# A change to a kernel

A Trainium2 kernel in raw Bass. Each change is traced through the code before it is run; then its result is given, and at the end why.

## The inputs

From the reference program:

~~~python
kernel_name = 'mk_cond_seq_d4_seqx_r4_b946c6'
~~~

The reference program's inputs, by name, type and shape:

~~~text
x: float32 [4, 512, 256]
cond_1024: float32 [4, 256]
L0_cond_norm1_w: float32 [256]
L0_cond_film1_w: float32 [256, 512]
L0_cond_film1_b: float32 [512]
L0_cond_q_w: float32 [256, 256]
L0_cond_q_b: float32 [256]
L0_cond_k_w: float32 [256, 256]
L0_cond_k_b: float32 [256]
L0_cond_v_w: float32 [256, 256]
L0_cond_v_b: float32 [256]
L0_cond_proj_w: float32 [256, 256]
L0_cond_proj_b: float32 [256]
L0_cond_norm2_w: float32 [256]
L0_cond_film2_w: float32 [256, 512]
L0_cond_film2_b: float32 [512]
L0_cond_mlp_w1: float32 [256, 1024]
L0_cond_mlp_b1: float32 [1024]
L0_cond_mlp_w2: float32 [1024, 256]
L0_cond_mlp_b2: float32 [256]
L1_cond_mat_qkv_w: float32 [768, 256]
L1_cond_q_bias: float32 [256]
L1_cond_v_bias: float32 [256]
L1_cond_scale_mul: float32 [1, 16, 1, 1]
L1_cond_proj_w: float32 [256, 256]
L1_cond_proj_b: float32 [256]
L1_cond_ada_w: float32 [1536, 256]
L1_cond_ada_b: float32 [1536]
L1_cond_fc1_w: float32 [1024, 256]
L1_cond_fc1_b: float32 [1024]
L1_cond_fc2_w: float32 [256, 1024]
L1_cond_fc2_b: float32 [256]
L2_cond_Wqkv: float32 [256, 768]
L2_cond_bqkv: float32 [768]
L2_cond_Wproj: float32 [256, 256]
L2_cond_bproj: float32 [256]
L2_cond_W1: float32 [256, 1024]
L2_cond_b1: float32 [1024]
L2_cond_W2: float32 [1024, 256]
L2_cond_b2: float32 [256]
L2_cond_Wt: float32 [256, 1536]
L2_cond_bt: float32 [1536]
L2_cond_g1: float32 [256]
L2_cond_be1: float32 [256]
L2_cond_g2: float32 [256]
L2_cond_be2: float32 [256]
L3_cond_ln_g: float32 [256]
L3_cond_ln_b: float32 [256]
L3_cond_Wg: float32 [256, 256]
L3_cond_bg: float32 [256]
L3_cond_Wb: float32 [256, 256]
L3_cond_bb: float32 [256]
L3_cond_Wqkv: float32 [768, 256]
L3_cond_bqkv: float32 [768]
L3_cond_Wp: float32 [256, 256]
L3_cond_bp: float32 [256]
L3_cond_W1: float32 [1024, 256]
L3_cond_b1: float32 [1024]
L3_cond_W2: float32 [256, 1024]
L3_cond_b2: float32 [256]
~~~

## The kernel

This version passes the check below. Parts that the changes do not touch are left out, as marked.

~~~python
from contextlib import ExitStack
import concourse.bass as bass
from concourse import mybir
F32 = mybir.dt.float32
F32R = mybir.dt.float32r
ALU = mybir.AluOpType
ACT = mybir.ActivationFunctionType
AX_X = mybir.AxisListType.X
LAYERS, BATCH, TOK, DIM, HID = 4, 4, 512, 256, 1024
HEADS, HD = 16, 16
P = 128
CH = DIM // P
TT = TOK // P
MT = HID // P
UNITS = HEADS // 4
JOBS = LAYERS * BATCH
TICKS = UNITS * TT
STAT, NORM = 6, 8
LEAD = 6
RING = 4
SBANKS = 3
PROBS = 8
BLK = 64
KS = 3 * HD
EPS = (1e-6, 1e-6, 1e-5, 1e-5)
SCALE = (DIM ** -0.5, 1.0, HD ** -0.5, 1.0)
C_Q, C_K, C_V, C_B1, C_MB, C_G, C_BE, N_COL = 0, 2, 4, 6, 14, 22, 26, 30
R_PB, R_FB, R_LB, POST_ROWS = 0, DIM, 2 * DIM, 3 * DIM
GATE_ROWS = 2 * DIM
LAYER_ROWS = POST_ROWS + GATE_ROWS
R_QK, R_SM, HEAD_ROWS = 0, 2 * DIM, 2 * DIM + HEADS
def layer(j):
    return j // BATCH
def batch(j):
    return j % BATCH
def multi(j):
    return layer(j) > 0
def prep(j):
    at = {t: [] for t in range(TICKS)}
    if j >= JOBS:
        return at
    at[0] += [("hT1", j, c) for c in range(CH)]
    if layer(j) == 1:
        at[2] += [("qktok", j, 0), ("qktok", j, 1)]
        at[3] += [("qkss", j, 0), ("qktok", j, 2), ("qkss", j, 1)]
        at[4] += [("qktok", j, 3), ("qkss", j, 2)]
        at[5] += [("qkss", j, 3), ("qkroot", j, 0), ("v", j, 0)]
        at[6] += [("qkrs", j, 0), ("qknorm", j, 0), ("qknorm", j, 1), ("v", j, 1)]
        at[6] += [("qknorm", j, 2), ("qknorm", j, 3)]
        at[7] += [(x, j, i) for i in range(2) for x in "qk"] + [("stack", UNITS * j, 0)]
    else:
        at[2] += [("q", j, 0)]
        at[3] += [("k", j, 0)]
        at[4] += [("q", j, 1)]
        at[5] += [("k", j, 1)]
        at[6] += [("v", j, 0), ("stack", UNITS * j, 0)]
        at[7] += [("v", j, 1)]
    at[9] += [("stack", UNITS * j + 1, 0)]
    at[12] += [("stack", UNITS * j + 2, 0)]
    return at
def post(j):
    at = {t: [] for t in range(TICKS)}
    if multi(j):
        at[1] += [("oT1", j, c) for c in range(TT)]
        at[2] += [("oT2", j, c) for c in range(CH)]
        at[3] += [("proj", j, 0)]
        at[4] += [("proj", j, 1)]
        at[5] += [("stat2", j, 0)]
        at[6] += [("norm2", j, 0)]
    if layer(j) < LAYERS - 1:
        at[7] += [("hT2", j, c) for c in range(CH)]
        for m, t in enumerate((8, 8, 9, 9, 10, 10, 11, 11)):
            at[t] += [("fc1", j, m)]
        at[10] += [("gelu", j, 0)]
        at[12] += [("gelu", j, 1)]
        for t in range(TT):
            at[12 + t] += [("fc2", j, t)]
    else:
        for t in range(TT):
            at[7 + t] += [("final", j, t)]
            at[10 + t] += [("store", j, t)]
    return at
def spread(main, rest):
    out, n = [], 0
    for i, step in enumerate(main):
        out.append(step)
        upto = len(rest) * (i + 1) // len(main)
        out += rest[n:upto]
        n = upto
    return out + rest[n:]
def single_window(w):
    j, n = w - 1, w + 1
    hT2, fc1, fc2 = [], [], []
# ... lines 94 to 96 left out
        fc2 = [("fc2", j, t) for t in range(TT)]
# ... lines 98 to 105 left out
    av = [("av0", w, 0), ("av0", w, 1)]
    proj = [("proj", w, 0), ("proj", w, 1)]
# ... lines 108 to 129 left out
    steps[i:i] = [split[1], load[2]]
    steps += [split[2], ("vones", n, 0)] + av + [("qktok", n, 0), ("qktok", n, 1)] + proj
    steps += [("qkss", n, 0), ("qktok", n, 2), ("qkss", n, 1), ("qktok", n, 3), ("qkss", n, 2), ("qkss", n, 3)]
    steps += [("qkroot", n, 0), ("v", n, 0)] + stats + [("qkrs", n, 0), ("v", n, 1)] + fc2[:1]
    steps += [("qknorm", n, t) for t in range(TT)] + norms + [(x, n, i) for i in range(2) for x in "qk"]
    steps += [("stack", u, 0), ("stack", u + 1, 0), ("stack", u + 2, 0)] + fc2[1:]
    steps += [("max", u, i) for i in range(16)]
    steps += [("max", u + 1, i) for i in range(4)] + [("shift", u, 0)] + [("max", u + 1, i) for i in range(4, 8)]
    return steps
def multi_window(w):
    before, after = post(w - 1), prep(w + 1)
    plan, last = [], layer(w) == LAYERS - 1
    for t in range(TICKS):
        g, c = divmod(t, TT)
        rest = after[t] + before[t] if t in (2, 3) else before[t] + after[t]
        if w + 2 < JOBS and t in (STAT, NORM):
            rest.append(("stat1" if t == STAT else "norm1", w + 2, 0))
        if t == 0:
            rest = [("stack", UNITS * w + 3, 0)] + rest
# ... lines 149 to 157 left out
            if batch(w) == 2 and t in (10, 12, 14):
                rest.append(("split_qkv", n, (t - 10) // 2))
        if batch(w) == 1:
            if t == 1:
                rest.append(("split_wp", layer(w), 0))
            if t in (3, 5, 7, 9) and not last:
                rest.append(("split_w1", layer(w), (t - 3) // 2))
        v = t + LEAD
        u = UNITS * w + v // TT
        maxima = [("max", u, 4 * (v % TT) + n) for n in range(4)] if u < UNITS * JOBS else []
        shift = []
        if v % TT == 0 and UNITS * w + v // TT - 1 < UNITS * JOBS:
            if last:
                shift = [("shift", u - 1, 0)]
            else:
                rest = rest[:len(rest) // 2] + [("shift", u - 1, 0)] + rest[len(rest) // 2:]
        s = [("scores", UNITS * w + g, 4 * c + n) for n in range(4)]
        if t > 0:
            av = [("av", UNITS * w + (t - 1) // TT, (t - 1) % TT)]
        else:
            av = [("av", UNITS * w - 1, TT - 1)] if w > BATCH else []
        m = maxima
        if any(step[0] == "gelu" for step in rest):
            n = rest.index(next(step for step in rest if step[0] == "gelu")) + 1
            plan += s[:2] + m[:1] + shift + s[2:] + m[1:2] + rest[:n] + m[2:3] + av + m[3:] + rest[n:]
        else:
            plan += spread(m[:1] + s[:2] + shift + m[1:2] + av + m[2:3] + s[2:] + m[3:], rest)
        if t in (8, 10, 12) and batch(w) == 2 and not last:
            plan.append(("load_qkv", layer(w) + 1, (t - 8) // 2))
        if t == 15 and batch(w) == 0:
            plan.append(("load_wp", layer(w), 0))
            if not last:
                plan.append(("load_w2", layer(w), 0))
        if t in (1, 3, 5, 7) and batch(w) == 1 and not last:
            plan.append(("load_w1", layer(w), t // 2))
        if t == 15 and batch(w) == 1 and not last and mod_rows(layer(w) + 1) > 1:
# ... lines 194 to 199 left out
def mod_rows(l):
    return 2 if l < LAYERS - 1 else 1
def plan_steps():
    plan = [("load_mod", 0, 0)] + [("load_qkv", 0, n) for n in range(3)] + [("load_mod", 0, 1), ("load_wp", 0, 0)]
    plan += [("load_w1", 0, n) for n in range(4)] + [("load_w2", 0, 0), ("stat1", 0, 0), ("norm1", 0, 0)]
    plan += [("modrow", 0, 0), ("mod", 0, 0)] + [("split_qkv", 0, n) for n in range(3)]
    plan += [s for t in range(TICKS) for s in prep(0)[t] if s[0] not in ("stack", "v")]
    plan += [("load_mod", 1, 0), ("stat1", 1, 0), ("norm1", 1, 0)]
    for w in range(BATCH):
        steps = single_window(w)
        if w == 0:
            i = steps.index(("mod", 0, 1))
            steps[i:i] = [("headscale", 1, 0), ("load_gate", 1, 0)]
        if w in (1, 2):
            steps = [("modrow", 1, w - 1)] + steps + [("mod", 1, w - 1), ("load_mod", w, 2 - w)]
        plan += steps
        if w == 2:
            plan.append(("load_qkv", 1, 0))
    for w in range(BATCH, JOBS):
        plan += multi_window(w)
    plan.append(("av", UNITS * JOBS - 1, TT - 1))
    for steps in post(JOBS - 1).values():
        plan += steps
    return plan
PLAN = plan_steps()
RINGED = ("hT1", "v", "qktok", "q", "k", "max", "shift", "oT1", "oT2", "proj", "hT2", "fc1",
          "fc2", "gate", "modrow", "mod", "pT0", "av0")
NTH, USE, USES = {}, {}, []
_count = {}
for _s in PLAN:
    _count[_s[0]] = _count.get(_s[0], 0) + 1
    NTH[_s] = _count[_s[0]]
    if _s[0] in RINGED:
        USE[_s] = len(USES)
        USES.append(_s)
TMP_BEFORE, _last = {}, {}
for _s in PLAN:
    if _s[0] in ("proj", "fc2"):
        _tiles = (2 * _s[2], 2 * _s[2] + 1) if _s[0] == "proj" else (_s[2],)
        TMP_BEFORE[_s] = sorted({_last[t] for t in _tiles if t in _last})
        _last.update({t: _s for t in _tiles})
PIECES = [s for s in PLAN if s[0].startswith("split")]
CUTS = [s for s in PLAN if s[0] in ("hT1", "hT2", "oT2", "av0")]
def nth(kind, a, i=0):
    return NTH[(kind, a, i)]
def use(kind, a, i=0):
    return USE[(kind, a, i)] + 1
def cond_blocks_kernel(nc, x, cond, cols, rows, wqkv, wp, w1, w2, wmod, wgate, out):
    x_v = x.rearrange("b (t p) d -> p b t d", p=P)
    out_v = out.rearrange("b (t p) d -> p b t d", p=P)
    with ExitStack() as ctx:
        def sb(name, shape, dt=F32):
            return ctx.enter_context(nc.sbuf_tensor(name, shape, dt))
        def sem(name):
            return ctx.enter_context(nc.semaphore(name))
        X = sb("X", [P, BATCH * TT, DIM])
# ... lines 256 to 289 left out
        qh = sb("qh", [P, 2, TOK], F32R)
        ql = sb("ql", [P, 2, TOK], F32R)
        kh = sb("kh", [P, 2, TOK], F32R)
        kl = sb("kl", [P, 2, TOK], F32R)
        SQ = [sb(f"SQ{i}", [P, 2, TOK], F32R) for i in range(4)]
        SK = [sb(f"SK{i}", [P, 2, TOK], F32R) for i in range(4)]
        VW = HEADS * (HD + 1)
        V = [sb(f"V{i}", [P, TT, VW + 16]) for i in range(2)]
        probs = sb("probs", [P, PROBS, TOK])
# ... lines 299 to 306 left out
        rstd = sb("rstd", [P, 2, TT])
        mhalf = sb("mhalf", [P, TT])
        ss = sb("ss", [P, TT, 2 * HEADS])
        rs = sb("rs", [P, TT, 2 * HEADS])
        rcp = sb("rcp", [P, 2, HEADS])
        nm0 = sb("nm0", [P, TT])
        nb0 = sb("nb0", [P, TT])
        sum0 = sb("sum0", [P, TT])
        rc0 = sb("rc0", [P, TT])
        ST = [ctx.enter_context(nc.psum_tensor(f"ST{i}", [P, TOK], F32)) for i in range(SBANKS)]
        AVB = ctx.enter_context(nc.psum_tensor("AVB", [P, TOK], F32))
        ring = [ctx.enter_context(nc.psum_tensor(f"ring{i}", [P, TOK], F32)) for i in range(RING)]
        def bank(kind, a, i=0):
            return ring[USE[(kind, a, i)] % RING]
        kinds = sorted({s[0] for s in PLAN if not s[0].startswith("load") and s[0] not in ("stack", "store")})
        done = {k: sem("done_" + k) for k in kinds}
        pe_ring = sem("pe_ring")
        pe_scores = sem("pe_scores")
        pe_av = sem("pe_av")
        pe_s0 = sem("pe_s0")
        unit_out = sem("unit_out")
        hi_ready = sem("hi_ready")
        sq_ready = sem("sq_ready")
        hi_in = {k: sem("hi_" + k) for k in ("hT1", "hT2", "oT2", "av0")}
        w_hi = sem("w_hi")
        rstd1, rstd2 = sem("rstd1"), sem("rstd2")
        ss_ready = sem("ss_ready")
        nb_ready = sem("nb_ready")
        exp0 = sem("exp0")
        y1, y2 = sem("y1"), sem("y2")
# ... lines 337 to 349 left out
        gates_ready = sem("gates_ready")
        final_dve = sem("final_dve")
        first_in = [sem(f"first_in{n}") for n in range(sum(s[1] == 0 for s in PIECES))]
        def STACK_IN(u):
            return 16 * 12 * ((u - UNITS * BATCH) // 4 + 1)
        def SHIFT_IN(u):
            return 16 * 2 * ((u - UNITS * BATCH) // 2 + 1)
        def slot_free(eng, u):
            if u - 4 >= UNITS * BATCH:
                eng.wait_ge(pe_scores, nth("scores", u - 4, 4 * TT - 1))
        def unit_job(u):
            return u // UNITS
        def wcond(l):
            return condS if l in (1, 2) else condT
        parts_of = {"split_qkv": (wqkv_h, wqkv_l), "split_wp": (wp_h, wp_l), "split_w1": (w1_h, w1_l)}
        def piece(kind, a, i):
            if a == 0:
                return gT[:, PIECES.index((kind, a, i)), :].rearrange("p (c n) -> p c n", c=CH)
            return raw[:, :, :]
        def whole(act, kind, a, i):
            n = CUTS.index((kind, a, i))
            if n >= 2:
                act.wait_ge(done[CUTS[n - 2][0]], nth(*CUTS[n - 2]))
            return full[:, n % 2, :]
        block = ctx.enter_context(nc.Block())
        @block.sync
        def _(sp):
# ... lines 377 to 379 left out
            for kind, a, i in PLAN:
                if kind in ("load_qkv", "load_wp", "load_w1"):
# ... lines 382 to 386 left out
                    got = raw_in if a > 0 else first_in[n]
                    sp.dma_start(piece(*step), src.rearrange("(c p) n -> p c n", p=P)).then_inc(got, 16)
                    if kind == "load_wp":
                        if a > 0:
                            sp.wait_ge(y2, nth("fc2", a * BATCH - 1, TT - 1))
                        r = a * LAYER_ROWS
                        sp.dma_start(rowp[:, :], rows[r:r + POST_ROWS].partition_broadcast(P)).then_inc(in_rowp, 16)
# ... lines 394 to 399 left out
                elif kind == "load_w2":
                    if a > 0:
                        sp.wait_ge(pe_ring, use("fc2", a * BATCH - 1, TT - 1))
                    sp.dma_start(w2_s[:, :, :], w2[a].rearrange("(m p) n -> p m n", p=P)).then_inc(in_w2, 16)
                elif kind == "load_mod":
                    if a > 0 and i == 0:
                        sp.wait_ge(pe_ring, use("modrow", a - 1, mod_rows(a - 1) - 1 if a > 1 else 0))
                    elif a > 0:
                        sp.wait_ge(pe_ring, use("modrow", a, 0))
                    dst = wgate_s if (a, i) == (0, 1) else wmod_s
                    src = wmod[a, :, 2 * DIM * i:2 * DIM * (i + 1)]
                    sp.dma_start(dst[:, :, :], src.rearrange("(c p) n -> p c n", p=P)).then_inc(in_mod[i], 16)
                elif kind == "load_gate":
                    if a > 1:
                        sp.wait_ge(pe_ring, use("gate", a * BATCH - 1))
                        sp.wait_ge(done["gate"], nth("gate", a * BATCH - 1))
                    else:
                        sp.wait_ge(pe_ring, use("modrow", 0, 1))
                    sp.dma_start(wgate_s[:, :, :], wgate[a - 1].rearrange("(c p) n -> p c n", p=P)).then_inc(in_gate, 16)
                    r = a * LAYER_ROWS + POST_ROWS
# ... lines 420 to 432 left out
                elif kind == "shift":
                    sp.wait_ge(done["shift"], nth("shift", a))
                    for par in range(2):
                        d = SQ[a % 4][BLK * par + KS:BLK * par + KS + 1, :, :]
# ... lines 437 to 447 left out
                        sp.wait_ge(done["final"], nth("final", a, 0) + i // 2)
                    sp.dma_start(out_v[:, batch(a), i], tok2[:, i, :]).then_inc(out_sem, 16)
            sp.wait_ge(out_sem, 16 * BATCH * TT)
        @block.tensor
        def _(pe):
            def claim(kind, a, i):
                n = USE[(kind, a, i)]
                if n >= RING:
                    k, b, m = USES[n - RING]
                    pe.wait_ge({"proj": y1, "fc2": y2}.get(k, hi_in.get(k, done[k])), nth(k, b, m))
                return ring[n % RING]
            def product(out, stationary, moving, first, last):
                (sh, sl), (mh, ml) = stationary, moving
                pe.matmul(out, sh, mh, start=first, stop=False)
                pe.matmul(out, sh, ml, start=False, stop=False)
                return pe.matmul(out, sl, mh, start=False, stop=last)
            pe.wait_ge(const_ready, 1)
            for kind, a, i in PLAN:
                o = claim(kind, a, i) if kind in RINGED else None
# ... lines 467 to 478 left out
                elif kind == "mod":
                    pe.wait_ge(done["modrow"], nth("modrow", a, i))
                    for m in range(4):
                        mm = pe.transpose(o[:, BATCH * m:BATCH * (m + 1)], mrow[:, m * P:(m + 1) * P],
# ... lines 483 to 507 left out
                    if layer(a) == 1:
                        pe.wait_ge(done["qknorm"], nth("qknorm", a, TT - 1))
                        for t in range(TT):
                            mm = pe.transpose(o[:, t * P:(t + 1) * P], qk[:, t, off:off + P], ident[:, :])
                    else:
                        for c in range(CH):
                            mm = product(o[:, :], [w[:, c, off:off + P] for w in (wqkv_h, wqkv_l)],
                                         [h[:, c, :] for h in (hT_h, hT_l)], c == 0, c == CH - 1)
                elif kind == "max":
                    if i == 0:
                        pe.wait_ge(stacked[a % 4], STACK_IN(a))
                    n, c = i % 4, i // 4
                    r = BLK * (n % 2)
                    mm = pe.matmul(o[:, :], SQ[a % 4][r:r + KS, n // 2, c * P:(c + 1) * P],
                                   SK[a % 4][r:r + KS, n // 2, :], start=True, stop=True)
                elif kind == "shift":
                    pe.wait_ge(done["max"], nth("max", a, 15))
                    mm = pe.transpose(o[0:16, 0:P], m16[:, a % 2, :], ident[:, :])
                elif kind == "scores":
                    t, c, n = nth("scores", a, i) - 1, i // 4, i % 4
                    if i == 0:
                        pe.wait_ge(shifted[a % 2], SHIFT_IN(a))
                    if t >= SBANKS:
                        pe.wait_ge(done["scores"], t + 1 - SBANKS)
                    else:
                        pe.wait_ge(exp0, BATCH * TT)
                    r = BLK * (n % 2)
                    mm = pe.matmul(ST[t % SBANKS][:, :], SK[a % 4][r:r + KS + 1, n // 2, c * P:(c + 1) * P],
                                   SQ[a % 4][r:r + KS + 1, n // 2, :], start=True, stop=True)
                    mm.then_inc(pe_scores, 1)
                    continue
                elif kind == "av":
                    j, g = divmod(a, UNITS)
                    t = nth("av", a, i) - 1
                    if i == 0:
                        pe.wait_ge(done["v"], nth("v", j, 1))
                        if t > 0:
                            pe.wait_ge(unit_out, t // TT)
                    for n in range(4):
                        pe.wait_ge(done["scores"], 4 * t + n + 1)
                        h = 4 * g + n
                        mm = pe.matmul(AVB[32 * n:32 * n + 32, :], V[j % 2][:, i, (HD + 1) * h:(HD + 1) * h + 32],
                                       probs[:, (4 * t + n) % PROBS, :],
                                       start=(i == 0), stop=(i == TT - 1))
                    mm.then_inc(pe_av, 1)
                    continue
                elif kind == "scores0":
                    t = nth("scores0", a, i) - 1
                    if i == 0:
                        pe.wait_ge(done["q"], nth("q", a, 1))
                        pe.wait_ge(done["k"], nth("k", a, 1))
                    if t >= SBANKS:
                        pe.wait_ge(exp0, t + 1 - SBANKS)
                    for c in range(CH):
                        mm = product(ST[t % SBANKS][:, :], [x[:, c, i * P:(i + 1) * P] for x in (qh, ql)],
                                     [x[:, c, :] for x in (kh, kl)], c == 0, c == CH - 1)
                    mm.then_inc(pe_s0, 1)
                    continue
                elif kind == "pT0":
                    pe.wait_ge(done["soft0"], nth("soft0", a, i))
                    for t in range(TT):
                        mm = pe.transpose(o[:, t * P:(t + 1) * P], probs[:, i, t * P:(t + 1) * P], ident[:, :])
                elif kind == "av0":
                    pe.wait_ge(done["pT0"], nth("pT0", a, TT - 1))
                    pe.wait_ge(done["v"], nth("v", a, 1))
                    for t in range(TT):
                        mm = pe.matmul(o[:, :], V[a % 2][:, t, i * P:(i + 1) * P], oU[:, t, :],
# ... lines 575 to 583 left out
                elif kind == "proj":
                    if multi(a):
                        pe.wait_ge(done["oT2"], nth("oT2", a, CH - 1))
                    else:
                        pe.wait_ge(done["av0"], nth("av0", a, 1))
                    pe.wait_ge(done["split_wp"], nth("split_wp", layer(a)))
                    for t in range(2):
# ... lines 591 to 601 left out
                elif kind == "fc2":
                    pe.wait_ge(in_w2, 16 * (layer(a) + 1))
                    for m in range(MT):
                        if m % (MT // 2) == 0:
                            pe.wait_ge(done["gelu"], nth("gelu", a, m // (MT // 2)))
                        mm = pe.matmul(o[:, 0:DIM], gT[:, m, i * P:(i + 1) * P], w2_s[:, m, :],
                                       start=(m == 0), stop=(m == MT - 1))
                if mm is not None:
                    mm.then_inc(pe_ring, 1)
        @block.scalar
        def _(act):
            act.wait_ge(cond_in, 16)
            act.activation(condE[:, :, :], condT[:, :, :], ACT.Exp, scale=-1.0).then_inc(e_ready, 1)
            act.wait_ge(cols_in, 16)
            for kind, a, i in PLAN:
                if kind.startswith("split"):
                    hi = parts_of[kind][0]
                    n = PIECES.index((kind, a, i))
                    got = first_in[n] if a == 0 else raw_in
                    act.wait_ge(got, 16 if a == 0 else 16 * (n + 1 - len(first_in)))
                    if a > 0:
                        last = {"split_qkv": ("v", a * BATCH - 1, 1), "split_wp": ("proj", a * BATCH - 1, 1),
                                "split_w1": ("fc1", a * BATCH - 1, MT - 1)}[kind]
                        act.wait_ge(pe_ring, use(*last))
                    act.activation(hi[:, :, DIM * i:DIM * (i + 1)], piece(kind, a, i), ACT.Copy).then_inc(w_hi, 1)
                elif kind == "headscale":
                    act.wait_ge(clip_ready, 1)
                    act.activation(smrow[:, :], smrow[:, :], ACT.Exp).then_inc(done[kind], 1)
                elif kind == "modrow":
                    act.wait_ge(pe_ring, use(kind, a, i))
                    if i > 0 or a > 0:
                        act.wait_ge(pe_ring, use("mod", a, 0) if i > 0 else use("mod", a - 1, mod_rows(a - 1) - 1))
                    act.activation(mrow[:, :], bank(kind, a, i)[0:BATCH, :], ACT.Copy
                                   ).then_inc(done[kind], 1)
                elif kind in ("hT1", "hT2"):
                    l, b, second = layer(a), batch(a), kind == "hT2"
                    act.wait_ge(pe_ring, use(kind, a, i))
                    act.wait_ge(done["mod"], nth("mod", l, min(int(second), mod_rows(l) - 1)))
                    n = 2 * second + i
                    if not second and a > 0 and i == 0:
                        act.wait_ge(pe_ring, use("v", a - 1, 1))
                    if second and i == 0:
                        act.wait_ge(pe_ring, use("proj", a, 1))
                        if a > 0:
                            act.wait_ge(pe_ring, use("fc1", a - 1, MT - 1))
                    hi = postT_h if second else hT_h
                    for dst in (whole(act, kind, a, i), hi[:, i, :]):
                        ins = act.activation(dst, bank(kind, a, i)[:, :], ACT.Identity,
                                             bias=modb[:, l % 2, n, b:b + 1], scale=mods[:, l % 2, n, b:b + 1])
                    ins.then_inc(hi_in[kind], 1)
                elif kind == "v":
                    act.wait_ge(pe_ring, use(kind, a, i))
                    if i == 0 and a >= 2:
                        if multi(a - 2):
                            act.wait_ge(pe_av, nth("av", UNITS * (a - 1) - 1, TT - 1))
                        else:
                            act.wait_ge(pe_ring, use("av0", a - 2, 1))
                    src = bank(kind, a, i)
                    if multi(a):
# ... lines 661 to 678 left out
                    act.activation(rs[:, :, :], ss[:, :, :], ACT.Sqrt).then_inc(done[kind], 1)
                elif kind in ("q", "k"):
                    l = layer(a)
                    act.wait_ge(pe_ring, use(kind, a, i))
                    col = (C_Q if kind == "q" else C_K) + i
                    if a > BATCH:
                        for g in range(UNITS):
                            act.wait_ge(stacked[g], STACK_IN(UNITS * (a - 1) + g))
                    elif a > 0:
                        act.wait_ge(pe_s0, nth("scores0", a - 1, TT - 1))
                    hi = qh if kind == "q" else kh
                    if l == 1:
                        act.activation(hi[:, i, :], bank(kind, a, i)[:, :], ACT.Copy).then_inc(hi_ready, 1)
                    else:
                        act.activation(hi[:, i, :], bank(kind, a, i)[:, :], ACT.Identity,
                                       bias=colv[:, l, col:col + 1]).then_inc(hi_ready, 1)
                elif kind == "scores":
                    n = nth("scores", a, i) - 1
                    act.wait_ge(pe_scores, n + 1)
                    if n >= PROBS:
                        act.wait_ge(pe_av, (n - PROBS) // 4 + 1)
                    elif n == 0:
                        act.wait_ge(pe_ring, use("pT0", BATCH - 1, TT - 1))
                    act.activation(probs[:, n % PROBS, :], ST[n % SBANKS][:, :], ACT.Exp,
                                   scale=SCALE[layer(unit_job(a))]).then_inc(done["scores"], 1)
                elif kind == "scores0":
                    t = nth("scores0", a, i) - 1
                    act.wait_ge(nb_ready, t + 1)
                    if t >= TT:
                        act.wait_ge(pe_ring, use("pT0", a - 1, i))
                        act.wait_ge(done["soft0"], nth("soft0", a - 1, i))
                    act.activation(probs[:, i, :], ST[t % SBANKS][:, :], ACT.Exp, bias=nb0[:, i:i + 1],
                                   scale=SCALE[0], accum_out=sum0[:, i:i + 1]).then_inc(exp0, 1)
                elif kind == "pT0":
                    act.wait_ge(pe_ring, use(kind, a, i))
                    if a > 0:
                        act.wait_ge(pe_ring, use("av0", a - 1, 1))
                    act.activation(oU[:, :, i * P:(i + 1) * P],
                                   bank(kind, a, i)[:, :].rearrange("p (k q) -> p k q", k=TT),
                                   ACT.Copy).then_inc(done[kind], 1)
                elif kind == "av0":
# ... lines 720 to 722 left out
                    for dst in (whole(act, kind, a, i), postT_h[:, i, :]):
                        ins = act.activation(dst, bank(kind, a, i)[:, :], ACT.Identity,
                                             bias=colv[:, 0, C_V + i:C_V + i + 1])
                    ins.then_inc(hi_in[kind], 1)
                elif kind == "av" and i == TT - 1:
                    act.wait_ge(pe_av, nth("av", a, i))
                    j, g = divmod(a, UNITS)
                    if g == 0 and j > BATCH:
                        act.wait_ge(pe_ring, use("oT1", j - 1, TT - 1))
                    if g == 0 and j == BATCH:
                        act.wait_ge(pe_ring, use("av0", j - 1, 1))
                    act.activation(oU[:, g, :], AVB[:, :], ACT.Copy).then_inc(unit_out, 1)
                elif kind == "oT2":
# ... lines 736 to 739 left out
                    elif i == 0:
                        act.wait_ge(pe_ring, use("proj", a - 1, 1))
                    for dst in (whole(act, kind, a, i), postT_h[:, i, :]):
                        ins = act.activation(dst, bank(kind, a, i)[:, :], ACT.Identity,
                                             bias=colv[:, l, C_V + i:C_V + i + 1],
                                             scale=(1.0 if l < LAYERS - 1 else DIM ** -0.5))
                    ins.then_inc(hi_in[kind], 1)
                elif kind == "gelu":
                    half = gT[:, i * MT // 2:(i + 1) * MT // 2, :]
# ... lines 749 to 751 left out
        def _(dve):
            n_seq = [0]
            def link(ins):
                n_seq[0] += 1
                ins.then_inc(dve_seq, 1)
                dve.wait_ge(dve_seq, n_seq[0])
# ... lines 758 to 765 left out
            for kind, a, i in PLAN:
# ... lines 767 to 772 left out
                elif kind == "mod":
# ... lines 774 to 777 left out
                    if nth(kind, a, i) > 1:
                        dve.wait_ge(done["mod"], nth(kind, a, i) - 1)
                    mb = colv[:, l, C_MB + 4 * i:C_MB + 4 * i + 4].unsqueeze(2).to_broadcast([P, 4, BATCH])
                    link(nc.vector.tensor_tensor(modr[:, :, :], bank(kind, a, i)[:, 0:4 * BATCH].rearrange(
# ... lines 782 to 788 left out
                    link(nc.vector.tensor_tensor(sc, sc, be, ALU.mult))
                    nc.vector.tensor_tensor(modb[:, q, n:n + 2, :], sc, sh, ALU.add).then_inc(done["mod"], 1)
                elif kind == "fc1":
                    dve.wait_ge(pe_ring, use(kind, a, i))
                    if i == 0:
                        if a > 0:
                            dve.wait_ge(pe_ring, use("fc2", a - 1, TT - 1))
                        else:
                            dve.wait_ge(done["split_w1"], nth("split_w1", 0, 3))
                    col = C_B1 + i
                    nc.vector.tensor_scalar(gT[:, i, :], bank(kind, a, i)[:, :], colv[:, layer(a), col:col + 1],
                                            None, ALU.add).then_inc(done[kind], 1)
                elif kind in ("hT1", "hT2", "oT2", "av0"):
                    dve.wait_ge(hi_in[kind], nth(kind, a, i))
                    lo, hi = [x[:, i, :] for x in ((hT_l, hT_h) if kind == "hT1" else (postT_l, postT_h))]
                    nc.vector.tensor_tensor(lo, full[:, CUTS.index((kind, a, i)) % 2, :], hi.bitcast(F32),
                                            ALU.subtract).then_inc(done[kind], 1)
                elif kind == "vones":
                    dve.wait_ge(pe_ring, use("av0", a - 2, 1))
                    nc.vector.memset(V[a % 2][:, :, :], 1.0).then_inc(done[kind], 1)
                elif kind == "gate":
# ... lines 810 to 816 left out
                    nc.vector.tensor_tensor(gates[:, a % 2, :], bank(kind, a)[:, :],
                                            rowg[:, :], ALU.add
                                            ).then_inc(done["gate"], 1)
                elif kind in ("stat1", "stat2"):
                    w = int(kind == "stat2")
                    l, b = layer(a), batch(a)
                    if w:
                        dve.wait_ge(done["proj"], nth("proj", a, 1))
                    elif l == 0:
                        dve.wait_ge(x_in[b], 16)
                    else:
                        dve.wait_ge(done["fc2"], nth("fc2", a - BATCH, TT - 1))
                    for t in range(TT):
                        ins = nc.vector.bn_stats(stats[:, w, t, :], X[:, TT * b + t, :])
# ... lines 831 to 875 left out
                elif kind == "qkss":
# ... lines 877 to 880 left out
                    nc.vector.tensor_reduce(ss[:, i, :], sq[:, :].rearrange("p (h d) -> p h d", d=HD),
                                            AX_X, ALU.add).then_inc(done[kind], 1)
                elif kind == "qkroot":
                    dve.wait_ge(done["qkss"], nth("qkss", a, TT - 1))
                    nc.vector.tensor_scalar(ss[:, :, :], ss[:, :, :], 1e-24, None, ALU.max).then_inc(ss_ready, 1)
                elif kind == "qkrs":
                    dve.wait_ge(done["qkroot"], nth("qkroot", a))
# ... lines 888 to 904 left out
                                                ALU.subtract).then_inc(done[kind], 1)
                    else:
                        nc.vector.scalar_tensor_tensor(out=lo[:, i, :], in0=bank(kind, a, i)[:, :],
                                                       scalar=colv[:, l, col:col + 1], in1=hi[:, i, :].bitcast(F32),
                                                       op0=ALU.add, op1=ALU.subtract).then_inc(done[kind], 1)
                elif kind == "max":
                    n, c = i % 4, i // 4
                    col = ((n % 2) * 2 + n // 2) * TT + c
                    dve.wait_ge(pe_ring, use(kind, a, i))
                    if i == 0 and a - 2 >= UNITS * BATCH:
                        dve.wait_ge(pe_ring, use("shift", a - 2))
                    nc.vector.tensor_reduce(m16[:, a % 2, col:col + 1], bank(kind, a, i)[:, :], AX_X, ALU.max,
                                            negate=True).then_inc(done["max"], 1)
                elif kind == "shift":
                    dve.wait_ge(pe_ring, use(kind, a))
                    if a - 2 >= UNITS * BATCH:
                        dve.wait_ge(shifted[a % 2], SHIFT_IN(a - 2))
                    r = 32 * (a % 2)
                    nc.vector.tensor_copy(cT[r:r + 16, :], bank(kind, a)[0:16, 0:P]).then_inc(done["shift"], 1)
                elif kind == "scores0":
                    t = nth(kind, a, i) - 1
                    dve.wait_ge(pe_s0, t + 1)
                    if t >= TT:
                        dve.wait_ge(exp0, t + 1 - TT)
                    link(nc.vector.tensor_reduce(nm0[:, i:i + 1], ST[t % SBANKS][:, :], AX_X, ALU.max, negate=True))
                    nc.vector.tensor_scalar(nb0[:, i:i + 1], nm0[:, i:i + 1], SCALE[0], None, ALU.mult
                                            ).then_inc(nb_ready, 1)
                elif kind == "soft0":
                    dve.wait_ge(exp0, nth(kind, a, i))
                    link(nc.vector.reciprocal(rc0[:, i:i + 1], sum0[:, i:i + 1]))
                    nc.vector.tensor_scalar(probs[:, i, :], probs[:, i, :], rc0[:, i:i + 1], None,
                                            ALU.mult).then_inc(done["soft0"], 1)
                elif kind == "oT1":
                    dve.wait_ge(pe_ring, use(kind, a, i))
# ... lines 939 to 947 left out
                elif kind in ("proj", "fc2"):
                    l = layer(a)
                    dve.wait_ge(pe_ring, use(kind, a, i))
                    for step in TMP_BEFORE[(kind, a, i)]:
                        dve.wait_ge(done[step[0]], nth(*step))
                    off = R_PB if kind == "proj" else R_FB
                    dve.wait_ge(in_rowp, 16 * (l + 1))
                    if kind == "proj":
                        nc.vector.tensor_tensor(tmp[:, 2 * i:2 * i + 2, :],
                                                bank(kind, a, i)[:, :].rearrange("p (t d) -> p t d", t=2),
                                                rowp[:, off:off + DIM].unsqueeze(1).to_broadcast([P, 2, DIM]), ALU.add
                                                ).then_inc(y1, 1)
                    else:
                        nc.vector.tensor_tensor(tmp[:, i, :], bank(kind, a, i)[:, 0:DIM], rowp[:, off:off + DIM],
                                                ALU.add).then_inc(y2, 1)
        @block.gpsimd
        def _(pool):
            n_seq = [0]
            def link(ins):
                n_seq[0] += 1
                ins.then_inc(pool_seq, 1)
                pool.wait_ge(pool_seq, n_seq[0])
# ... lines 970 to 973 left out
            for kind, a, i in PLAN:
                if kind.startswith("split"):
                    hi, lo = [w[:, :, DIM * i:DIM * (i + 1)] for w in parts_of[kind]]
                    pool.wait_ge(w_hi, PIECES.index((kind, a, i)) + 1)
                    nc.gpsimd.tensor_tensor(lo, piece(kind, a, i), hi.bitcast(F32), ALU.subtract
                                            ).then_inc(done[kind], 1)
# ... lines 980 to 996 left out
                elif kind in ("proj", "fc2"):
                    l, b = layer(a), batch(a)
                    n, t = (2, 2 * i) if kind == "proj" else (1, i)
                    pool.wait_ge(y1 if kind == "proj" else y2, nth(kind, a, i))
                    y = tmp[:, t:t + n, :]
                    if l in (1, 2):
                        pool.wait_ge(done["gate"], nth("gate", a))
                        off = 0 if kind == "proj" else DIM
                        g = gates[:, a % 2, off:off + DIM].unsqueeze(1).to_broadcast([P, n, DIM])
# ... lines 1006 to 1012 left out
                elif kind == "gate" and layer(a) == LAYERS - 1:
                    pool.wait_ge(done["gate"], nth("gate", a))
                    gm, bt = gates[:, a % 2, 0:DIM], gates[:, a % 2, DIM:2 * DIM]
                    if batch(a) > 0:
# ... lines 1017 to 1033 left out
def kernel(**inputs):
# ... lines 1035 to 1039 left out
    def regroup(w):
        return w.reshape(HEADS, HD, 3, -1).transpose(2, 0, 1, 3).reshape(3 * DIM, -1)
    def parts(w, order):
        return np.concatenate([w[..., DIM * n:DIM * (n + 1)] for n in order], axis=-1)
    def by_unit(w, blocks):
        out = [w[..., DIM * n:DIM * (n + 1)] for n in range(w.shape[-1] // DIM)]
        for n in range(blocks):
            v = out[n].reshape(-1, UNITS, 2, 2, HD).transpose(0, 2, 1, 3, 4)
            out[n] = v.reshape(w.shape[:-1] + (DIM,))
        return np.concatenate(out, axis=-1)
# ... lines 1050 to 1086 left out
    for name, a in host.items():
        a = np.ascontiguousarray(a)
        arrays[f"in_{name}"] = a
        args.append(nc.dram_tensor(f"in_{name}", a.shape, mybir.dt.from_np(a.dtype), kind="ExternalInput").ap())
    out = nc.dram_tensor("out", (BATCH, TOK, DIM), F32, kind="ExternalOutput").ap()
# ... lines 1092 to 1095 left out
~~~

## The check

Each version is built for the chip and then run in the instruction-level simulator with its race detector on. The run must end, and the outputs must be finite and agree with the reference within bounds. A version can fail by a data race, a semaphore race, a deadlock, NaN or inf, wrong values, a read of memory that it has not written, or a refusal by the build. The simulator fills memory that was never written with NaN and refuses most reads of bytes that still belong to an earlier tile.

## Change 1, to the kernel above

~~~diff
--- before.py
+++ after.py
@@ -17,8 +17,7 @@
 TICKS = UNITS * TT
 STAT, NORM = 6, 8
 LEAD = 6
-RING = 4
-SBANKS = 3
+RING = 7
 PROBS = 8
 BLK = 64
 KS = 3 * HD
@@ -136,6 +135,10 @@
     steps += [("max", u, i) for i in range(16)]
     steps += [("max", u + 1, i) for i in range(4)] + [("shift", u, 0)] + [("max", u + 1, i) for i in range(4, 8)]
     return steps
+def row_pairs(scores, maxima):
+    if not maxima:
+        return scores
+    return [s for n in (0, 2) for s in (scores[n], maxima[n + 1], scores[n + 1], maxima[n])]
 def multi_window(w):
     before, after = post(w - 1), prep(w + 1)
     plan, last = [], layer(w) == LAYERS - 1
@@ -164,24 +167,15 @@
                 rest.append(("split_w1", layer(w), (t - 3) // 2))
         v = t + LEAD
         u = UNITS * w + v // TT
-        maxima = [("max", u, 4 * (v % TT) + n) for n in range(4)] if u < UNITS * JOBS else []
-        shift = []
-        if v % TT == 0 and UNITS * w + v // TT - 1 < UNITS * JOBS:
-            if last:
-                shift = [("shift", u - 1, 0)]
-            else:
-                rest = rest[:len(rest) // 2] + [("shift", u - 1, 0)] + rest[len(rest) // 2:]
-        s = [("scores", UNITS * w + g, 4 * c + n) for n in range(4)]
+        plan += row_pairs([("scores", UNITS * w + g, 4 * c + n) for n in range(4)],
+                          [("max", u, 4 * (v % TT) + n) for n in range(4)] if u < UNITS * JOBS else [])
         if t > 0:
-            av = [("av", UNITS * w + (t - 1) // TT, (t - 1) % TT)]
-        else:
-            av = [("av", UNITS * w - 1, TT - 1)] if w > BATCH else []
-        m = maxima
-        if any(step[0] == "gelu" for step in rest):
-            n = rest.index(next(step for step in rest if step[0] == "gelu")) + 1
-            plan += s[:2] + m[:1] + shift + s[2:] + m[1:2] + rest[:n] + m[2:3] + av + m[3:] + rest[n:]
-        else:
-            plan += spread(m[:1] + s[:2] + shift + m[1:2] + av + m[2:3] + s[2:] + m[3:], rest)
+            plan.append(("av", UNITS * w + (t - 1) // TT, (t - 1) % TT))
+        elif w > BATCH:
+            plan.append(("av", UNITS * w - 1, TT - 1))
+        if v % TT == 0 and u - 1 < UNITS * JOBS:
+            plan.append(("shift", u - 1, 0))
+        plan += [s for s in rest if s[0] == "gelu"] + [s for s in rest if s[0] != "gelu"]
         if t in (8, 10, 12) and batch(w) == 2 and not last:
             plan.append(("load_qkv", layer(w) + 1, (t - 8) // 2))
         if t == 15 and batch(w) == 0:
@@ -223,7 +217,7 @@
     return plan
 PLAN = plan_steps()
 RINGED = ("hT1", "v", "qktok", "q", "k", "max", "shift", "oT1", "oT2", "proj", "hT2", "fc1",
-          "fc2", "gate", "modrow", "mod", "pT0", "av0")
+          "fc2", "gate", "modrow", "mod", "pT0", "av0", "scores", "scores0")
 NTH, USE, USES = {}, {}, []
 _count = {}
 for _s in PLAN:
@@ -313,7 +307,6 @@
         nb0 = sb("nb0", [P, TT])
         sum0 = sb("sum0", [P, TT])
         rc0 = sb("rc0", [P, TT])
-        ST = [ctx.enter_context(nc.psum_tensor(f"ST{i}", [P, TOK], F32)) for i in range(SBANKS)]
         AVB = ctx.enter_context(nc.psum_tensor("AVB", [P, TOK], F32))
         ring = [ctx.enter_context(nc.psum_tensor(f"ring{i}", [P, TOK], F32)) for i in range(RING)]
         def bank(kind, a, i=0):
@@ -321,9 +314,7 @@
         kinds = sorted({s[0] for s in PLAN if not s[0].startswith("load") and s[0] not in ("stack", "store")})
         done = {k: sem("done_" + k) for k in kinds}
         pe_ring = sem("pe_ring")
-        pe_scores = sem("pe_scores")
         pe_av = sem("pe_av")
-        pe_s0 = sem("pe_s0")
         unit_out = sem("unit_out")
         hi_ready = sem("hi_ready")
         sq_ready = sem("sq_ready")
@@ -356,7 +347,7 @@
             return 16 * 2 * ((u - UNITS * BATCH) // 2 + 1)
         def slot_free(eng, u):
             if u - 4 >= UNITS * BATCH:
-                eng.wait_ge(pe_scores, nth("scores", u - 4, 4 * TT - 1))
+                eng.wait_ge(pe_ring, use("scores", u - 4, 4 * TT - 1))
         def unit_job(u):
             return u // UNITS
         def wcond(l):
@@ -454,7 +445,8 @@
                 n = USE[(kind, a, i)]
                 if n >= RING:
                     k, b, m = USES[n - RING]
-                    pe.wait_ge({"proj": y1, "fc2": y2}.get(k, hi_in.get(k, done[k])), nth(k, b, m))
+                    freed = {"proj": y1, "fc2": y2, "scores0": exp0}.get(k, hi_in.get(k))
+                    pe.wait_ge(done[k] if freed is None else freed, nth(k, b, m))
                 return ring[n % RING]
             def product(out, stationary, moving, first, last):
                 (sh, sl), (mh, ml) = stationary, moving
@@ -524,18 +516,12 @@
                     pe.wait_ge(done["max"], nth("max", a, 15))
                     mm = pe.transpose(o[0:16, 0:P], m16[:, a % 2, :], ident[:, :])
                 elif kind == "scores":
-                    t, c, n = nth("scores", a, i) - 1, i // 4, i % 4
+                    c, n = i // 4, i % 4
                     if i == 0:
                         pe.wait_ge(shifted[a % 2], SHIFT_IN(a))
-                    if t >= SBANKS:
-                        pe.wait_ge(done["scores"], t + 1 - SBANKS)
-                    else:
-                        pe.wait_ge(exp0, BATCH * TT)
                     r = BLK * (n % 2)
-                    mm = pe.matmul(ST[t % SBANKS][:, :], SK[a % 4][r:r + KS + 1, n // 2, c * P:(c + 1) * P],
+                    mm = pe.matmul(o[:, :], SK[a % 4][r:r + KS + 1, n // 2, c * P:(c + 1) * P],
                                    SQ[a % 4][r:r + KS + 1, n // 2, :], start=True, stop=True)
-                    mm.then_inc(pe_scores, 1)
-                    continue
                 elif kind == "av":
                     j, g = divmod(a, UNITS)
                     t = nth("av", a, i) - 1
@@ -552,17 +538,12 @@
                     mm.then_inc(pe_av, 1)
                     continue
                 elif kind == "scores0":
-                    t = nth("scores0", a, i) - 1
                     if i == 0:
                         pe.wait_ge(done["q"], nth("q", a, 1))
                         pe.wait_ge(done["k"], nth("k", a, 1))
-                    if t >= SBANKS:
-                        pe.wait_ge(exp0, t + 1 - SBANKS)
                     for c in range(CH):
-                        mm = product(ST[t % SBANKS][:, :], [x[:, c, i * P:(i + 1) * P] for x in (qh, ql)],
+                        mm = product(o[:, :], [x[:, c, i * P:(i + 1) * P] for x in (qh, ql)],
                                      [x[:, c, :] for x in (kh, kl)], c == 0, c == CH - 1)
-                    mm.then_inc(pe_s0, 1)
-                    continue
                 elif kind == "pT0":
                     pe.wait_ge(done["soft0"], nth("soft0", a, i))
                     for t in range(TT):
@@ -685,7 +666,7 @@
                         for g in range(UNITS):
                             act.wait_ge(stacked[g], STACK_IN(UNITS * (a - 1) + g))
                     elif a > 0:
-                        act.wait_ge(pe_s0, nth("scores0", a - 1, TT - 1))
+                        act.wait_ge(pe_ring, use("scores0", a - 1, TT - 1))
                     hi = qh if kind == "q" else kh
                     if l == 1:
                         act.activation(hi[:, i, :], bank(kind, a, i)[:, :], ACT.Copy).then_inc(hi_ready, 1)
@@ -694,12 +675,12 @@
                                        bias=colv[:, l, col:col + 1]).then_inc(hi_ready, 1)
                 elif kind == "scores":
                     n = nth("scores", a, i) - 1
-                    act.wait_ge(pe_scores, n + 1)
+                    act.wait_ge(pe_ring, use(kind, a, i))
                     if n >= PROBS:
                         act.wait_ge(pe_av, (n - PROBS) // 4 + 1)
                     elif n == 0:
                         act.wait_ge(pe_ring, use("pT0", BATCH - 1, TT - 1))
-                    act.activation(probs[:, n % PROBS, :], ST[n % SBANKS][:, :], ACT.Exp,
+                    act.activation(probs[:, n % PROBS, :], bank(kind, a, i)[:, :], ACT.Exp,
                                    scale=SCALE[layer(unit_job(a))]).then_inc(done["scores"], 1)
                 elif kind == "scores0":
                     t = nth("scores0", a, i) - 1
@@ -707,7 +688,7 @@
                     if t >= TT:
                         act.wait_ge(pe_ring, use("pT0", a - 1, i))
                         act.wait_ge(done["soft0"], nth("soft0", a - 1, i))
-                    act.activation(probs[:, i, :], ST[t % SBANKS][:, :], ACT.Exp, bias=nb0[:, i:i + 1],
+                    act.activation(probs[:, i, :], bank(kind, a, i)[:, :], ACT.Exp, bias=nb0[:, i:i + 1],
                                    scale=SCALE[0], accum_out=sum0[:, i:i + 1]).then_inc(exp0, 1)
                 elif kind == "pT0":
                     act.wait_ge(pe_ring, use(kind, a, i))
@@ -923,10 +904,10 @@
                     nc.vector.tensor_copy(cT[r:r + 16, :], bank(kind, a)[0:16, 0:P]).then_inc(done["shift"], 1)
                 elif kind == "scores0":
                     t = nth(kind, a, i) - 1
-                    dve.wait_ge(pe_s0, t + 1)
+                    dve.wait_ge(pe_ring, use(kind, a, i))
                     if t >= TT:
                         dve.wait_ge(exp0, t + 1 - TT)
-                    link(nc.vector.tensor_reduce(nm0[:, i:i + 1], ST[t % SBANKS][:, :], AX_X, ALU.max, negate=True))
+                    link(nc.vector.tensor_reduce(nm0[:, i:i + 1], bank(kind, a, i)[:, :], AX_X, ALU.max, negate=True))
                     nc.vector.tensor_scalar(nb0[:, i:i + 1], nm0[:, i:i + 1], SCALE[0], None, ALU.mult
                                             ).then_inc(nb_ready, 1)
                 elif kind == "soft0":
~~~

### Trace

1. The hunks, in diff order.
   - Constants: `RING` goes from 4 to 7 and `SBANKS` goes away (PSUM).
   - `row_pairs` is new and interleaves four scores with four maxima.
   - `multi_window`: a tick becomes pairs, av, shift, then gelu and the remaining steps.
   - `RINGED` gains "scores" and "scores0", so `USE`, `bank` and `pe_ring` cover them.
   - The `ST` banks and the semaphores `pe_scores` and `pe_s0` are removed.
   - `slot_free` waits on `pe_ring`.
   - `claim` maps scores0 to `exp0`.
   - The PE branches for scores and scores0 write `o`, lose their bank waits and fall through to the `pe_ring` increment.
   - The ACT q/k, scores and scores0 branches and the DVE scores0 branch wait on `pe_ring` and read `bank(...)`.

2. PSUM space. Before: 3 ST + 1 AVB + 4 ring = 8 tensors of [128, 512] fp32, 2 KiB per partition each. After: 1 + 7 = 8. The Trainium skill's PSUM page gives 8 banks of 2 KiB per partition, so the total is exact and legal.

3. Does a ring bank get reused while a score is still being read? `claim` for use n waits for use n-7. For scores, `freed` is None, so the wait is `done["scores"]` at `nth(k, b, m)`, incremented by the ACT exp that reads the bank. For scores0 it is `exp0`, and the exp itself follows `act.wait_ge(nb_ready, t + 1)`, which DVE raises after its linked max over the same bank. Both readers are finished. The old `exp0, BATCH * TT` wait guarded only ST, which is gone. Bank reuse is sound.

4. Can the shared ring deadlock? Each claim waits on a step earlier in `PLAN`. ACT scores n = 4t waits `pe_av` for (n-8)//4+1 = t-1 avs; the last of them, av index t-2, stands in tick t-1. DVE's and ACT's other printed waits also name earlier steps. Gelu 0 in tick 10 needs fc1 0 to 3 from ticks 8 and 9, and fc2 in tick 12 follows gelu 1 because gelu is placed first. The shift for u-1 stands at t = 2, 6, 10, 14, and scores of that unit begin two ticks later. No cycle appears in the printed lines.

5. `slot_free` and the q wait: `pe_ring` at `use("scores", u-4, 15)` is reached once that matmul has completed, since the TensorE page says matmuls start and complete in program order. The substitution is as strong as the old counter.

6. `row_pairs` by hand, with scores s0..s3 and maxima m0..m3. For n=0: s0, m1, s1, m0. For n=2: s2, m3, s3, m2. Scores keep order 0,1,2,3, so `n = nth(...) - 1` and the probs slots match the av waits `4 * t + n + 1`. The maxima, however, run 1,0,3,2. Every line keyed to max index 0 or 15 therefore needs testing: the PE stacked wait, the DVE m16 wait and the PE shift wait.

7. DVE: `if i == 0 and a - 2 >= UNITS * BATCH: dve.wait_ge(pe_ring, use("shift", a - 2))`. Max (u,1) now writes `m16[:, u%2, col]` before that line. Is the old transpose of shift u-2 still reading? Max (u,1) first does `dve.wait_ge(pe_ring, use(kind, a, i))`, a higher `pe_ring` count than that of shift u-2, which precedes it on PE. That wait orders it, so nothing is lost.

8. PE shift: `pe.wait_ge(done["max"], nth("max", a, 15))`. The last group runs 13,12,15,14, so this value is one short: max 14 increments afterwards. In tick 2 of w=4 the ring uses before shift(17) are s0,m1,s1,m0,s2,m3,s3,m2 of that tick. The shift's claim reaches seven back, to m1 of unit 18, whose DVE increment comes after all 16 maxima of unit 17. There the claim makes up the shortfall.
   At the end it does not obviously do so. For w=15, t=10, v=16 and u=64, so the maxima are empty. If no left-out gate use falls between, the order is m3 s3 m2 | s0 s1 s2 s3 shift(63), and seven back is m3, that is max (63,15). The DVE reduction of (63,14) writing `m16` would then be unordered with the transpose that reads `m16[:, 1, :]`.

9. PE max: `if i == 0: pe.wait_ge(stacked[a % 4], STACK_IN(a))`. The matmul of max reads `SQ[a % 4]` and `SK[a % 4]`, which the stack DMAs fill; `STACK_IN` counts 16 * 12, so twelve DMAs per unit.
   At t=2 of w=4: v=8, u=16+2=18, v%4=0. The pairs give s0 = scores (16,8), then max (18,1). For max (18,1), i is 1, so PE skips the stacked wait and reads `SQ[2][64:112, 0, 0:128]` and `SK[2][64:112, 0, :]`. Only the next max, (18,0), waits `stacked[2] >= 192`.

10. Does anything else order those DMAs before max (18,1)? Units 16 and 17 begin in `single_window` with ascending indices, so they wait on `stacked[0]` and `stacked[1]`, not `stacked[2]`. The scores of unit 16 wait on `shifted[0]`, another DMA and semaphore. The other printed wait on `stacked` is ACT's in q/k for a > BATCH: job 5 is layer 1, with q at tick 7, after tick 2. The claim of max (18,1) waits only on a consumer of an earlier bank.
   The DMA page says only the full completion count shows that the data has landed, that DMAs are not ordered by issue, and that a later DMA's count says nothing about an earlier one's engines that it does not use; the shift DMAs (8 rows) use fewer engines than the stack DMAs (16 rows), so being issued earlier gives no edge here. The PE read is unordered with the DMA writes of `SQ[2]` and `SK[2]`.
   The pattern recurs for unit 19 at t=6, unit 20 at t=10 and so on. For reused slots the DMA also overwrites older data.

11. The remaining operands. The scores output `o` is a full [128, 512] fp32 bank, legal for TensorE. ACT and DVE read PSUM legally. AVB is untouched. `freed` is never truth-tested, only compared with None. The builder has nothing to refuse in the printed lines.

12. Weighing. The certain fault is max (u,1) reading SQ/SK ahead of the `stacked` wait, first met at unit 18; it needs no particular timing to be unordered. The m16 race at unit 63 comes much later. The data may well have landed by then, so NaN or stale values would depend on timing, while the race detector looks at ordering. The forecast is a data race between the stack DMAs and the PE max matmul.

Verdict before the run: it fails with a data race (chance of passing: 4 in 100).

### Result

The version failed with a data race.

~~~text
RaceCondition: Single-core race (core 0)
READ(SK2) without proper synchronization with prior op WRITE(SK2) that updates stacked2 to 128, but this READ only waited on stacked2 >= 0. The prior op is SDMA packets on HWDGE queue of SP (qSPDynamicHW) engines 0,1,2,3,4,5,6,7,8,9,10,11,12,13,14,15 (#58 on engine 0).
Prior Instruction I-126 :  SP DMACopy out=[dt.float32@SK2_set+65536:[[1024, 16], [1, 1024]]] in=[dt.float32@kh_set+81920:[[1024, 16], [1, 1024]]] queue=qSPDynamicHW mode=Copy oob_is_err=True cce_op=AluOpType.bypass single_packet=False ant_dge_precooked=False  update:S[stacked2]+=16
Current Instruction I-2443 :  PE Matmult wait:S[done_scores]>=6 out=[dt.float32@ring4_set:[[512, 128], [1, 512]]] in=[dt.float32r@SK2_set+65536:[[1024, 48], [1, 512]], dt.float32r@SQ2_set+65536:[[1024, 48], [1, 128]]] start_tensor_calc=True stop_tensor_calc=True tile_size=(64, 128) tile_position=(64, 0)  update:S[pe_ring]++1
~~~

## Trying a fix

Step 9 found this: PE I-2443 is max (18,1), reading SK2 and SQ2 from partition 64 (65536/1024) before any stacked2 wait. SP I-126 brings stacked2 to 128 of 192. Its `done_scores >= 6` is only the claim. Step 8's shift wait has the same slip.

~~~diff
--- before.py
+++ after.py
@@ -507,5 +507,5 @@
                                          [h[:, c, :] for h in (hT_h, hT_l)], c == 0, c == CH - 1)
                 elif kind == "max":
-                    if i == 0:
+                    if i in (0, 1):
                         pe.wait_ge(stacked[a % 4], STACK_IN(a))
                     n, c = i % 4, i // 4
@@ -514,5 +514,5 @@
                                    SK[a % 4][r:r + KS, n // 2, :], start=True, stop=True)
                 elif kind == "shift":
-                    pe.wait_ge(done["max"], nth("max", a, 15))
+                    pe.wait_ge(done["max"], max(nth("max", a, n) for n in (14, 15)))
                     mm = pe.transpose(o[0:16, 0:P], m16[:, a % 2, :], ident[:, :])
                 elif kind == "scores":
~~~

Whichever of max 0 and 1 comes first now waits for all twelve stack DMAs, and the shift waits for the later of max 14 and 15, in ascending and paired order alike. Both waits name earlier steps of `PLAN`, so no cycle arises. The DVE wait on the old shift is already covered by the higher `pe_ring` count. PSUM stays at eight banks. The remaining risk is a left-out line that relied on the old order within a tick. Chance of passing: 85 in 100.

The patched version passed the check.

The run confirms that the two changed PE waits pass together; neither was tested alone, and the patched version was not run on a chip. The patch cures the fault: the first max matmul of a unit now waits for the stack DMAs, and the second repeats a satisfied wait. It keeps the pairing and the seven-bank ring. The shift wait takes the larger count, so it covers both orders. No further place shows in the printed lines.

## Why change 1 failed

The rule is from the Trainium skill's DMA page: only the full completion count shows that a transfer's data has landed. Before the change the maxima ran in ascending order, so the wait under `i == 0` stood in front of every read of the unit. A chip has no other protection here either and could read rows not yet written. How often that would happen is not run.

The trace in hindsight. The forecast before the failing run was right. Steps 9 and 10 decided it and hold: the first max matmul of unit 18, at t=2, reads `SK[2]` and `SQ[2]` with no wait on `stacked[2]` before it.

Step 1 is loose on ACT's scores0 branch: its hunk changes only the bank, and the branch still waits for the scores through `nb_ready`, as step 3 says.

Step 7 holds: max (u,1) waits on its own later `pe_ring` count, so the DVE line keyed to index 0 can stay as it is, and the patched version passed with it. Step 8's shortfall at unit 63 was never run alone and depends on left-out gate lines. The patched version does not have it, because its shift waits for the larger of the counts for maxima 14 and 15.

Step 4's deadlock finding covers only printed lines. The failing run does not settle it, but the patched version ran to its end.

To carry over. When a change reorders steps within a group, test every line keyed to the group's first or last index. A DMA wait under `i == 0` and a "last one done" count no longer cover the whole group once another index goes first or last.
